# Transformer layer: self-attention, differential cross-attention, routed and shared experts

A Trainium2 kernel in Tile, and a series of changes to it. Each change is traced through the code, then its result is given.

The first phase walks over ticks. Each batch contributes attention, normalisation and routing steps at fixed tick offsets, sixteen ticks after the batch before it, and leaves its rows in the DRAM tiles `xp`, `acc` and `x2T_d`. The second phase walks over slots: it picks up to `CAP` tokens per expert, gathers them, runs pairs of experts and adds their results into `acc`. The generator `shared` computes the shared expert in blocks of `TB` tokens, one step per `next`, and `keep` copies each half block into `ys[k]`; from slot `END` on, `finish` adds the parts, computes their statistics and returns the closure that normalises the rows and writes them out. The `InOrder` wrappers `pe`, `dve`, `act` and `pool` keep the instructions issued through them on the tensor, vector, scalar and gpsimd engines in code order, while tracked accesses and pool slots order everything else.

## The inputs

The reference program's inputs, by name, type and shape:

~~~text
x: float32 [32, 256, 256]
ctx_1024: float32 [32, 120, 256]
L0_attn_qkv_w: float32 [256, 768]
L0_attn_qkv_b: float32 [768]
L0_attn_out_w: float32 [256, 256]
L0_attn_out_b: float32 [256]
L0_xattn_in_proj_weight: float32 [768, 256]
L0_xattn_in_proj_bias: float32 [768]
L0_xattn_out_proj_weight: float32 [256, 256]
L0_xattn_out_proj_bias: float32 [256]
L0_xattn_lambda_q1: float32 [8]
L0_xattn_lambda_k1: float32 [8]
L0_xattn_lambda_q2: float32 [8]
L0_xattn_lambda_k2: float32 [8]
L0_ffn_router_weight: float32 [64, 256]
L0_ffn_expert_bias: float32 [64]
L0_ffn_w1: float32 [64, 256, 128]
L0_ffn_w2: float32 [64, 128, 256]
L0_ffn_sw1: float32 [512, 256]
L0_ffn_sw2: float32 [256, 512]
~~~

## The kernel

This version passes the check below. Parts that the changes do not touch are left out, as marked.

~~~python
import math
from contextlib import ExitStack
import numpy as np
import concourse.bass as bass
import concourse.tile as tile
from concourse import mybir
from concourse.masks import make_identity
from concourse._compat import with_exitstack
F32 = mybir.dt.float32
I32 = mybir.dt.int32
AF = mybir.ActivationFunctionType
ALU = mybir.AluOpType
AX = mybir.AxisListType
PSUM = bass.MemoryType.PSUM
P = 128
D = 256
H = 16
HD = 16
PW = 32
NE = 64
TOPK = 6
CAP = 96
F = 128
SF = 512
LN_EPS = 1e-5
LAMBDA_INIT = 0.8 - 0.6 * math.exp(-0.3 * 0)
LOW = -1.0e30
LOWER = -3.0e38
XPW = D + NE
# ... lines 30 to 53 left out
):
    nc = tc.nc
    B, T, _ = x.shape
    S = cond.shape[1]
    NI = T // P
    NT = B * T
    assert T == 2 * P and S <= P
    const = ctx.enter_context(tc.tile_pool(name="const", bufs=1))
    dram = ctx.enter_context(tc.tile_pool(name="dram", bufs=1, space=bass.MemoryType.DRAM))
    xp = dram.tile([NT + CAP, XPW], F32, name="xp")
    acc = [dram.tile([NT + CAP, D], F32, name=f"acc{n}") for n in range(2)]
    x2T_d = dram.tile([D, NT], F32, name="x2T_d")
    ident = const.tile([P, P], F32, name="ident")
    make_identity(nc, ident)
    def weights(src, name, pool=const):
        k, m = src.shape
        t = pool.tile([P, k // P, m], F32, name=name)
        nc.sync.dma_start(out=t, in_=src.rearrange("(c p) m -> p c m", p=P))
        return t
    def row(src, name):
        n = src.shape[0]
        t = const.tile([P, n], F32, name=name)
        nc.scalar.dma_start(out=t, in_=src.unsqueeze(0).to_broadcast([P, n]))
        return t
    w_qkv = weights(qkv_w, "w_qkv")
    b_qk = row(qkv_b[: 2 * D], "b_qk")
    cosr = const.tile([P, NI, HD], F32, name="cosr")
    sinr = const.tile([P, NI, HD], F32, name="sinr")
# ... lines 82 to 93 left out
    bv = const.tile([P, 2, D // P], F32, name="bv")
    nc.scalar.dma_start(out=bv[:, 0, :], in_=qkv_b[2 * D :].rearrange("(c p) -> p c", p=P))
    nc.scalar.dma_start(out=bv[:, 1, :], in_=xin_b[2 * D :].rearrange("(c p) -> p c", p=P))
    mhalf = const.tile([P, 4], F32, name="mhalf")
    nc.gpsimd.memset(mhalf, -0.5)
    rank_i = const.tile([P, NT // P], I32, name="rank_i")
    nc.gpsimd.iota(rank_i, pattern=[[-P, NT // P]], base=NT, channel_multiplier=-1)
    rank = const.tile([P, NT // P], F32, name="rank")
    nc.vector.tensor_copy(rank, rank_i)
    slot_i = const.tile([P, 1], I32, name="slot_i")
    nc.gpsimd.iota(slot_i, pattern=[[0, 1]], base=0, channel_multiplier=1)
    slot_f = const.tile([P, 1], F32, name="slot_f")
    nc.vector.tensor_copy(slot_f, slot_i)
    zero = const.tile([P, XPW], F32, name="zero")
    nc.gpsimd.memset(zero, 0.0)
    nc.scalar.dma_start(out=xp[NT : NT + CAP, :], in_=zero[:CAP])
    for a in acc:
        nc.scalar.dma_start(out=a[NT : NT + CAP, :], in_=zero[:CAP, :D])
    lam_v = const.tile([P, 4, HD // 2], F32, name="lam_v")
    for n, v in enumerate(lams):
        nc.scalar.dma_start(out=lam_v[:, n, :], in_=v.unsqueeze(0).to_broadcast([P, HD // 2]))
    lam_p = const.tile([P, 2, HD // 2], F32, name="lam_p")
    lam_q = lam_v.rearrange("p (a b) d -> p a b d", b=2)
    nc.vector.tensor_mul(lam_p, lam_q[:, :, 0, :], lam_q[:, :, 1, :])
    lam_s = const.tile([P, 2], F32, name="lam_s")
    nc.vector.tensor_reduce(lam_s, lam_p, AX.X, ALU.add)
    lam_e = const.tile([P, 2], F32, name="lam_e")
    nc.scalar.activation(lam_e, lam_s, AF.Exp)
    lam = const.tile([P, 1], F32, name="lam")
    nc.vector.tensor_sub(lam, lam_e[:, 0:1], lam_e[:, 1:2])
    nc.vector.tensor_scalar(lam, lam, LAMBDA_INIT, 1.0 - LAMBDA_INIT, ALU.add, ALU.mult)
    coef = const.tile([P, 2, H], F32, name="coef")
    nc.vector.memset(coef[:, 0, :], 1.0 - LAMBDA_INIT)
    nc.vector.tensor_copy(coef[:, 1, :], lam.to_broadcast([P, H]))
    with (
        tc.tile_pool(name="bps", bufs=1, space=PSUM) as bps,
        tc.tile_pool(name="bsb", bufs=1) as bsb,
    ):
        for n, (w, b) in enumerate(((w_out, b_out), (w_xout, b_xout))):
            ps = bps.tile([P, D], F32, name=f"bps{n}")
            for c in range(D // P):
                nc.tensor.matmul(
                    ps,
                    lhsT=bv[:, n, c : c + 1].to_broadcast([P, P]),
                    rhs=w[:, c, :],
                    start=(c == 0),
                    stop=(c == D // P - 1),
                )
            if n == 0:
                nc.vector.tensor_add(b, ps, b)
            else:
                more = bsb.tile([P, D], F32, name="more")
                nc.vector.tensor_sub(lam, coef[:, 0, 0:1], coef[:, 1, 0:1])
                nc.vector.tensor_scalar(more, ps, lam, None, ALU.mult)
                nc.vector.tensor_add(b, more, b)
    class InOrder:
        def __init__(self, engine):
            self.engine, self.last = engine, None
        def __getattr__(self, name):
            f = getattr(self.engine, name)
            def call(*args, **kwargs):
                ins = f(*args, **kwargs)
                if self.last is not None:
                    tc.add_manual_dep(
                        ins.ins,
                        self.last.name,
                        mybir.DependencyInfo(
                            mybir.DependencyClass.NoSync, mybir.DependencyReason.DATA
                        ),
                        reason="program order",
                    )
                self.last = ins.ins
                return ins
            return call
    pe, dve, act, pool = (InOrder(e) for e in (nc.tensor, nc.vector, nc.scalar, nc.gpsimd))
    ffn = ctx.enter_context(tc.tile_pool(name="ffn", bufs=2))
    scp = ctx.enter_context(tc.tile_pool(name="scp", bufs=2, space=PSUM))
    trp = ctx.enter_context(tc.tile_pool(name="trp", bufs=4, space=PSUM))
    def bank():
        return trp.tile([P, 512], F32, tag="tr", name="tr")
    GROUP = 4
    NR = CAP // 8
    found = [const.tile([P, CAP + GROUP * P], F32, name=f"found{n}") for n in range(2)]
    nc.gpsimd.memset(found[0], 0.0)
    def best_round(step, dst, src):
        n, out = divmod(step, 2)
        if out == 0:
            dve.max(dst[:, 8 * n : 8 * n + 8], src)
        elif n < NR - 1:
            dve.match_replace(
                out=src,
                in_to_replace=dst[:, 8 * n : 8 * n + 8],
                in_values=src,
                imm_value=-1.0,
            )
    TB = min(512, NT)
    NQ = TB // P
    NBLK = NT // TB
    ys, whole = {}, set()
    def shared(ypool):
        def load(k):
            t = ffn.tile([P, D // P, TB], F32, tag="x2T", name="x2T")
            nc.sync.dma_start(
                out=t,
                in_=x2T_d[:, k * TB : (k + 1) * TB].rearrange("(c p) t -> p c t", p=P),
            )
            return t
        def gelu(hp, gT):
            act.activation(gT, hp[:, :, :TB], AF.Gelu_apprx_tanh)
        def keep(k, q2, ps):
            if q2 == 0:
                ys[k] = ypool().tile([P, NQ, D], F32, tag="y", name="y")
            act.copy(ys[k][:, 2 * q2 : 2 * q2 + 2, :], ps)
            if 2 * q2 + 2 == NQ:
                whole.add(k)
        before = None
        loaded = {0: load(0)}
        gTs = {}
        for k in range(NBLK + 1):
            for f2 in range(2):
                if k == NBLK:
                    continue
                if f2 == 1 and k + 1 < NBLK:
                    loaded[k + 1] = load(k + 1)
                if before:
                    before()
                hp = scp.tile([P, 2, 512], F32, tag="sc", name="h")
                for f in range(2):
                    f0 = (2 * f2 + f) * P
                    for c in range(D // P):
                        pe.matmul(
                            hp[:, f, :TB],
                            lhsT=w_s1[:, c, f0 : f0 + P],
# ... lines 227 to 230 left out
                gT = gTs[k, f2] = ffn.tile([P, 2, TB], F32, tag="gT", name="gT", bufs=4)
                before = lambda hp=hp, gT=gT: gelu(hp, gT)
                yield
            for q2 in range(NQ // 2):
                if k == 0:
                    continue
# ... lines 237 to 239 left out
                for q in range(2):
                    for f in range(SF // P):
                        pe.matmul(
                            ps[:, q, :],
                            lhsT=gTs[k - 1, f // 2][
                                :, f % 2, (2 * q2 + q) * P : (2 * q2 + q + 1) * P
                            ],
                            rhs=w_s2[:, f, :],
                            start=(f == 0),
                            stop=(f == SF // P - 1),
                        )
                before = lambda k=k, q2=q2, ps=ps: keep(k - 1, q2, ps)
                yield
        before()
        yield
    with ExitStack() as one:
        pads = one.enter_context(tc.tile_pool(name="pads", bufs=1))
        wk = one.enter_context(tc.tile_pool(name="wk", bufs=2))
        small = one.enter_context(tc.tile_pool(name="small", bufs=2))
        hs = HD // 2
        TICKS = 16
        def padded(shape, name, n, ones=()):
            out = []
            for i in range(n):
                t = pads.tile(shape, F32, name=f"{name}{i}")
                nc.gpsimd.memset(t, 0.0)
                for view in ones:
                    nc.vector.memset(view(t), 1.0)
                out.append(t)
            return out
        c0, c1 = slice(HD, HD + 1), slice(HD + 1, HD + 2)
        pad_qk = padded([P, NI, 2, H, PW], "pad_qk", 2, [lambda t: t[:, :, 1, :, c0]])
        pad_v = padded([P, NI, H, PW], "pad_v", 2, [lambda t: t[:, :, :, c0]])
        pad_xq = padded([P, NI, H, PW], "pad_xq", 2)
        pad_xk = padded(
            [P, 2, H, PW], "pad_xk", 1, [lambda t: t[:, 0, :, c0], lambda t: t[:, 1, :, c1]]
        )
        pad_xv = padded([P, H, PW], "pad_xv", 2, [lambda t: t[:, :, c0]])
        all_vals = []
        for i in range(2):
            t = pads.tile([P, NI, NE + 8], F32, name=f"vals{i}")
            nc.vector.memset(t, LOW)
            all_vals.append(t)
        plan = {}
        def both(v):
            return v.unsqueeze(1).to_broadcast([P, NI, v.shape[1]])
        class Batch:
            def __init__(self, b):
                self.b = b
                self.qk, self.v, self.xq, self.xk, self.xv, self.vals = (
                    p[b % len(p)] for p in (pad_qk, pad_v, pad_xq, pad_xk, pad_xv, all_vals)
                )
                self.ps = {}
                self.t = {}
                self.m1, self.e1, self.m2, self.e2 = 0, 10, 40, 50
                for tick, part, f, *args in self.steps():
                    plan.setdefault((TICKS * b + tick, part), []).append((f, args))
            def steps(self):
                b = self.b
                out = [
                    (-19, "pre", self.load),
                    (-14, "mm", self.transpose, "xT", lambda: self.xt),
                    (-13, "pre", self.moved, "xT"),
                    (-13, "mm", self.project_qk, 0),
                    (-12, "pre", self.rotate, 0),
                    (-11, "mm", self.project_qk, 1),
                    (-10, "pre", self.rotate, 1),
                    (-10, "pre", self.bias_x),
                    (-9, "mm", self.project_v),
                    (-8, "pre", self.put_v),
                    (-6, "mm", self.heads, "kT", 0, lambda i: self.qk[:, i, 1]),
                    (-6, "mm", self.heads, "kT", 1, lambda i: self.qk[:, i, 1]),
                    (-5, "pre", self.heads_moved, "kT", 0),
                    (-5, "pre", self.heads_moved, "kT", 1),
                    (-4, "mm", self.heads, "qT", 0, lambda i: self.qk[:, i, 0]),
                    (-4, "mm", self.heads, "qT", 1, lambda i: self.qk[:, i, 0]),
                    (-3, "pre", self.heads_moved, "qT", 0),
                    (-3, "pre", self.heads_moved, "qT", 1),
                    (6, "mm", self.heads, "qT", 0, lambda i: self.qk[:, i, 0]),
                    (7, "pre", self.heads_moved, "qT", 0),
                    (8, "mm", self.heads, "qT", 1, lambda i: self.qk[:, i, 0]),
                    (9, "pre", self.heads_moved, "qT", 1),
                    (12, "av", self.values, 0),
# ... lines 323 to 330 left out
                    (21, "pre", self.weigh, 1),
                    (22, "mm", self.transpose, "aT", lambda: self.at),
                    (24, "pre", self.moved, "aT"),
                    (25, "mm", self.project, "aT", "o", w_out),
                    (26, "pre", self.residual_1),
                    (26, "post", self.stats, 1),
                    (27, "post", self.normalise, 1),
                    (29, "mm", self.transpose, "x1T", lambda: self.x1),
                    (31, "pre", self.moved, "x1T"),
                    (31, "mm", self.project, "x1T", "q", w_xin[:, :, :D]),
                    (32, "pre", self.put_q),
                    (32, "pre", self.bias_x1),
                    (34, "mm", self.heads, "yT", 0, lambda i: self.xq[:, i]),
                    (35, "pre", self.heads_moved, "yT", 0),
                    (36, "mm", self.heads, "yT", 1, lambda i: self.xq[:, i]),
                    (37, "pre", self.heads_moved, "yT", 1),
                    (21, "mm", self.cond_transpose),
# ... lines 348 to 353 left out
                    (30, "pre", self.keys_moved, 1),
                    (46, "mm", self.heads, "yT", 0, lambda i: self.xq[:, i]),
                    (48, "pre", self.heads_moved, "yT", 0),
                    (48, "mm", self.heads, "yT", 1, lambda i: self.xq[:, i]),
                    (49, "pre", self.heads_moved, "yT", 1),
                    (52, "av", self.xvalues, 0),
# ... lines 360 to 369 left out
                    (63, "pre", self.xweigh, 1),
                    (64, "mm", self.transpose, "bT", lambda: self.at),
                    (65, "pre", self.moved, "bT"),
                    (65, "mm", self.project, "bT", "o", w_xout),
                    (66, "pre", self.residual_2),
                    (66, "post", self.stats, 2),
                    (67, "post", self.normalise, 2),
                    (68, "mm", self.transpose, "x2T", lambda: self.xpt),
                    (70, "pre", self.moved, "x2T"),
                    (70, "pre", self.store),
# ... lines 380 to 388 left out
                ]
                if b % GROUP == GROUP - 1 and b < B - 1:
                    out += [(83 + n, "post", self.merge, n) for n in range(2 * NR)]
                return out
            def transpose(self, key, src):
                src = src()
                ps = self.ps[key] = bank().rearrange("p (c t) -> p c t", c=D // P)
                for i in range(NI):
                    for c in range(D // P):
                        pe.transpose(
                            ps[:, c, i * P : (i + 1) * P], src[:, i, c * P : (c + 1) * P], ident
                        )
            def moved(self, key):
                t = self.t[key] = wk.tile([P, D // P, T], F32, tag="T2", name="T2", bufs=3)
                act.copy(t, self.ps.pop(key))
            def heads(self, key, gg, pad):
                ps = self.ps[key, gg] = bank().rearrange("p (g t) -> p g t", g=2)
                for g in range(2):
                    for i in range(NI):
                        h0 = 4 * (2 * gg + g)
                        pe.transpose(
                            ps[:, g, i * P : (i + 1) * P],
                            pad(i)[:, h0 : h0 + 4, :].rearrange("p h w -> p (h w)"),
                            ident,
                        )
            def heads_moved(self, key, gg):
                tag = "kT" if key == "kT" else "qT"
                t = self.t[key, gg] = wk.tile(
                    [P, 2, T], F32, tag=tag, name=tag, bufs=4 if tag == "kT" else 8
                )
                act.copy(t, self.ps.pop((key, gg)))
# ... lines 420 to 431 left out
            def stats(self, n):
                r = self.x1 if n == 1 else self.xpt
                st = small.tile([P, NI, 6], F32, tag="st", name="st")
                self.mv = small.tile([P, NI, 2], F32, tag="mv", name="mv")
                for i in range(NI):
                    dve.bn_stats(st[:, i, :], r[:, i, :D])
                    dve.bn_aggr(self.mv[:, i, :], st[:, i, :])
                rs = small.tile([P, NI], F32, tag="rs", name="rs")
                pool.tensor_scalar(rs, self.mv[:, :, 1], LN_EPS, None, ALU.add)
                self.rstd = small.tile([P, NI], F32, tag="rstd", name="rstd")
                pool.tensor_tensor(self.rstd, rs, mhalf[:, :NI], ALU.pow)
            def normalise(self, n):
                r = self.x1 if n == 1 else self.xpt
                for i in range(NI):
                    dve.tensor_scalar(
                        r[:, i, :D],
                        r[:, i, :D],
                        self.mv[:, i, 0:1],
                        self.rstd[:, i : i + 1],
                        ALU.subtract,
                        ALU.mult,
                    )
            def load(self):
                self.xt = wk.tile([P, NI, D], F32, tag="xt", name="xt", bufs=3)
                nc.sync.dma_start(out=self.xt, in_=x[self.b].rearrange("(i p) d -> p i d", p=P))
            def project_qk(self, i):
                ps = self.ps["qk", i] = bank()
                for c in range(D // P):
                    pe.matmul(
                        ps,
                        lhsT=self.t["xT"][:, c, i * P : (i + 1) * P],
                        rhs=w_qkv[:, c, : 2 * D],
                        start=(c == 0),
                        stop=(c == D // P - 1),
                    )
            def project_v(self):
                self.project("xT", "v", w_qkv[:, :, 2 * D :])
            def rotate(self, i):
                if i == 0:
                    pool.memset(self.qk[:, :, 0, :, c0], 0.0)
                qkb = wk.tile([P, 2 * H, HD], F32, tag="qkb", name="qkb")
# ... lines 473 to 475 left out
                rc = wk.tile([P, 2 * H, HD], F32, tag="rc", name="rc", bufs=1)
# ... lines 477 to 483 left out
            def bias_x(self):
                pool.tensor_add(self.xt, self.xt, both(b_out))
            def put_v(self):
                act.copy(
                    self.v[:, :, :, :HD].rearrange("p i h d -> p (i h) d"),
                    self.ps.pop("v").rearrange("p i (h d) -> p (i h) d", h=H),
                )
            def cond_transpose(self):
                ct = wk.tile([S, D], F32, tag="ct", name="ct")
                nc.sync.dma_start(out=ct, in_=cond[self.b])
                ps = self.ps["c"] = bank().rearrange("p (c t) -> p c t", c=2)
                for c in range(D // P):
                    pe.transpose(ps[:, c, :S], ct[:, c * P : (c + 1) * P], ident[:S, :S])
            def cond_moved(self):
                t = self.t["c"] = wk.tile([P, D // P, S], F32, tag="cT", name="cT", bufs=1)
                act.copy(t, self.ps.pop("c")[:, :, :S])
            def cond_project(self):
                kv = self.ps["kv"] = bank()
                for c in range(D // P):
                    pe.matmul(
                        kv[:S, :],
                        lhsT=self.t["c"][:, c, :],
                        rhs=w_xin[:, c, D:],
                        start=(c == 0),
                        stop=(c == D // P - 1),
                    )
            def put_kv(self):
                kvh = self.ps.pop("kv")[:S, :].rearrange("p (a h d) -> p a h d", a=2, h=H)
                bk = b_xqk[:S, D:].rearrange("p (h d) -> p h d", h=H)
                for s in range(2):
                    cols = slice(s * hs, (s + 1) * hs)
                    dve.tensor_add(self.xk[:S, s, :, cols], kvh[:, 0, :, cols], bk[:, :, cols])
                act.copy(self.xv[:S, :, :HD], kvh[:, 1])
            def keys_transpose(self, gg):
                ps = self.ps["k2", gg] = bank().rearrange("p (g t) -> p g t", g=4)
                for g2 in range(2):
                    for s in range(2):
                        h0 = 4 * (2 * gg + g2)
                        pe.transpose(
                            ps[:, 2 * g2 + s, :S],
                            self.xk[:S, s, h0 : h0 + 4, :].rearrange("p h w -> p (h w)"),
                            ident[:S, :S],
                        )
            def keys_moved(self, gg):
                if gg == 0:
                    self.kT2 = wk.tile([P, 4, 2, S], F32, tag="kT2", name="kT2")
                act.copy(
                    self.kT2[:, 2 * gg : 2 * gg + 2].rearrange("p g s k -> p (g s) k"),
                    self.ps.pop(("k2", gg))[:, :, :S],
                )
            def maxima(self, k):
                cross = k >= self.m2
                g, j0 = divmod(2 * (k - (self.m2 if cross else self.m1)), 4)
                sc = scp.tile([P, 2, 512], F32, tag="sc", name="sc")
# ... lines 538 to 554 left out
                def read():
                    h0 = 4 * g + j0
                    if cross:
                        dve.tensor_reduce(
                            self.xq[:, :, h0 : h0 + 2, HD : HD + 2].rearrange(
                                "p i h s -> p h i s"
                            ),
                            sc[:, :, : NI * 2 * S].rearrange(
                                "p h (i s k) -> p h i s k", i=NI, s=2
                            ),
                            AX.X,
                            ALU.max,
                            negate=True,
                        )
                    else:
                        dve.tensor_reduce(
                            self.qk[:, :, 0, h0 : h0 + 2, HD].rearrange("p i h -> p h i"),
                            sc.rearrange("p h (i k) -> p h i k", i=NI),
                            AX.X,
                            ALU.max,
                            negate=True,
                        )
                return mms, read
            def weights(self, k):
# ... lines 579 to 581 left out
                sc = scp.tile([P, 2, 512], F32, tag="sc", name="sc")
# ... lines 583 to 593 left out
                def read():
                    pt = wk.tile([P, 2, 512], F32, tag="pt", name="pt", bufs=4)
                    scale = 1.0 / math.sqrt(hs) if cross else HD**-0.5
                    act.activation(pt[:n], sc[:n], AF.Exp, scale=scale)
                    self.t["pt", g, j0] = pt
                return mms, read
            def values(self, g):
                gg, g2 = divmod(g, 2)
                if g2 == 0:
                    self.ps["av"] = trp.tile([P, 2, T], F32, tag="tr", name="av")
# ... lines 604 to 613 left out
            def values_moved(self, gg):
                ot = self.t["ot", gg] = wk.tile([P, 2, T], F32, tag="ot", name="ot", bufs=6)
                act.copy(ot, self.ps.pop("av"))
            def back(self, i):
                ps = self.ps["b", i] = bank()
                for g in range(4):
                    pe.transpose(
                        ps[:, g * P : (g + 1) * P],
                        self.t["ot", g // 2][:, g % 2, i * P : (i + 1) * P],
                        ident,
                    )
            def weigh(self, i):
                if i == 0:
                    self.at = wk.tile([P, NI, D], F32, tag="at", name="at")
                pw = self.ps.pop(("b", i)).rearrange("p (h w) -> p h w", h=H)
                rd = small.tile([P, H], F32, tag="rd", name="rd")
                dve.reciprocal(rd, pw[:, :, HD])
                dve.tensor_mul(
                    self.at[:, i, :].rearrange("p (h d) -> p h d", h=H),
                    pw[:, :, :HD],
                    rd.unsqueeze(2).to_broadcast([P, H, HD]),
                )
            def residual_1(self):
                self.x1 = wk.tile([P, NI, D], F32, tag="x1", name="x1", bufs=3)
                dve.tensor_add(self.x1, self.ps.pop("o"), self.xt)
            def put_q(self):
                ps = self.ps.pop("q")
                pool.memset(self.xq[:, :, :, HD : HD + 2], 0.0)
                for i in range(NI):
                    dve.tensor_add(
                        self.xq[:, i, :, :HD],
                        ps[:, i, :].rearrange("p (h d) -> p h d", h=H),
                        b_xqk[:, :D].rearrange("p (h d) -> p h d", h=H),
                    )
            def bias_x1(self):
                pool.tensor_add(self.x1, self.x1, both(b_xout))
            def xvalues(self, g):
                av = self.ps["av"] = trp.tile([P, 2, T], F32, tag="tr", name="av")
# ... lines 652 to 661 left out
            def xvalues_moved(self, g):
                ot = self.t["ot", g] = wk.tile([P, 2, T], F32, tag="ot", name="ot", bufs=6)
                act.copy(ot, self.ps.pop("av"))
            def xback(self, i):
                for s in range(2):
                    ps = self.ps["xb", s] = bank()
                    for g in range(4):
                        pe.transpose(
                            ps[:, g * P : (g + 1) * P],
                            self.t["ot", g][:, s, i * P : (i + 1) * P],
                            ident,
                        )
            def xweigh(self, i):
                if i == 0:
                    self.at = wk.tile([P, NI, D], F32, tag="at", name="at")
                rd = small.tile([P, 2, H], F32, tag="rd2", name="rd2")
                parts = wk.tile([P, 2, D], F32, tag="parts", name="parts", bufs=1)
                for s in range(2):
# ... lines 680 to 686 left out
                    )
                pool.tensor_sub(self.at[:, i, :], parts[:, 0, :], parts[:, 1, :])
            def residual_2(self):
                self.xpt = wk.tile([P, NI, XPW], F32, tag="xpt", name="xpt")
                dve.tensor_add(self.xpt[:, :, :D], self.ps.pop("o"), self.x1)
            def router(self):
                lg = self.ps["lg"] = bank()[:, : NI * NE].rearrange("p (i e) -> p i e", i=NI)
                srcT = self.t.pop("x2T")
                for i in range(NI):
                    for c in range(D // P):
                        pe.matmul(
                            lg[:, i, :],
                            lhsT=srcT[:, c, i * P : (i + 1) * P],
# ... lines 700 to 703 left out
            def sigmoid(self):
                self.sg = small.tile([P, NI, NE], F32, tag="sg", name="sg")
                act.activation(self.sg, self.ps.pop("lg"), AF.Exp, scale=-1.0)
            def route(self, n):
                sg, vl = self.sg, self.vals
                if n == 0:
                    dve.tensor_scalar(sg, sg, 1.0, None, ALU.add)
                    dve.reciprocal(sg, sg)
                elif n == 1:
                    dve.tensor_add(vl[:, :, :NE], sg, both(b_expert))
                    self.best = small.tile([P, NI, 8], F32, tag="best", name="best")
# ... lines 715 to 717 left out
                elif n == 2:
                    rest = small.tile([P, NI, NE + 8], F32, tag="rest", name="rest")
# ... lines 720 to 726 left out
                    sel = self.sel = small.tile([P, NI, NE], F32, tag="sel", name="sel")
                    dve.tensor_tensor(sel, vl[:, :, :NE], rest[:, :, :NE], ALU.not_equal)
                    kt = self.kt = small.tile([P, NI, NE], F32, tag="kt", name="kt")
                    own = rank[:, NI * self.b : NI * (self.b + 1)]
                    pool.tensor_mul(kt, sel, own.unsqueeze(2).to_broadcast([P, NI, NE]))
                elif n == 3:
                    dve.tensor_mul(sg, sg, self.sel)
                else:
                    tot = small.tile([P, NI], F32, tag="tot", name="tot")
                    dve.tensor_reduce(tot, sg, AX.X, ALU.add)
                    dve.tensor_scalar(tot, tot, 1e-20, None, ALU.add)
                    dve.reciprocal(tot, tot)
                    dve.tensor_mul(
                        self.xpt[:, :, D:], sg, tot.unsqueeze(2).to_broadcast([P, NI, NE])
                    )
                    nc.sync.dma_start(
                        out=xp[self.b * T : (self.b + 1) * T, :].rearrange(
                            "(i p) d -> p i d", p=P
# ... lines 745 to 747 left out
            def ranks(self):
                kps = self.ps["k"] = bank()[:, :P]
                pe.transpose(kps, self.kt.rearrange("p i e -> p (i e)"), ident)
            def ranks_moved(self):
                m, n = divmod(self.b, GROUP)
                at = CAP + n * P
                act.copy(found[m % 2][:, at : at + P], self.ps.pop("k"))
            def merge(self, n):
                m = self.b // GROUP
                best_round(n, found[(m + 1) % 2], found[m % 2])
            def store(self):
                cols = slice(self.b * T, (self.b + 1) * T)
                nc.sync.dma_start(
                    out=x2T_d[:, cols].rearrange("(c p) t -> p c t", p=P), in_=self.t["x2T"]
                )
                nc.sync.dma_start(
                    out=acc[0][cols, :].rearrange("(i p) d -> p i d", p=P),
                    in_=self.xpt[:, :, :D],
                )
                nc.sync.dma_start(
                    out=acc[1][cols, :].rearrange("(i p) d -> p i d", p=P),
                    in_=zero[:, :D].unsqueeze(1).to_broadcast([P, NI, D]),
                )
        batches = [Batch(b) for b in range(B)]
        ypools = []
        pieces = shared(lambda: ypools[0])
        def run(tick, part):
            for f, args in plan.pop((tick, part), ()):
                f(*args)
        for tick in range(min(plan)[0], max(plan)[0] + 1):
            run(tick, "pre")
            pairs = []
            for bt in batches:
                k = tick - TICKS * bt.b
                if bt.m1 <= k < bt.m1 + 8 or bt.m2 <= k < bt.m2 + 8:
                    pairs.append(bt.maxima(k))
                if bt.e1 <= k < bt.e1 + 8 or bt.e2 <= k < bt.e2 + 8:
                    pairs.append(bt.weights(k))
            for n in range(2):
                for mms, _ in pairs:
                    for dst, lhsT, rhs in mms[2 * n : 2 * n + 2]:
                        pe.matmul(dst, lhsT=lhsT, rhs=rhs, start=True, stop=True)
            for _, read in pairs:
                read()
            run(tick, "av")
            run(tick, "mm")
            if tick - TICKS * (B - 1) in (60, 64, 67, 71):
                next(pieces)
            run(tick, "post")
        assert not plan
    with ExitStack() as two:
        ypool = two.enter_context(tc.tile_pool(name="ypool", bufs=NBLK))
        ypools.append(ypool)
        wpool = two.enter_context(tc.tile_pool(name="wpool", bufs=1))
        ew = two.enter_context(tc.tile_pool(name="ew", bufs=2))
        wk = two.enter_context(tc.tile_pool(name="wk2", bufs=2))
        small = two.enter_context(tc.tile_pool(name="small2", bufs=3))
        m = B // GROUP
        half = found[m % 2]
        for n in range(2 * NR):
            best_round(n, half, found[(m - 1) % 2])
        merged = wpool.tile([NE, 2 * CAP], F32, name="merged")
        first = wpool.tile([NE, CAP], F32, name="first")
        nc.sync.dma_start(out=merged[:, CAP:], in_=half[NE:, :CAP])
        dve.tensor_copy(merged[:, :CAP], half[:NE, :CAP])
        for n in range(2 * NR):
            best_round(n, first, merged)
        EG = 4
        AHEAD = 8
        START = 10
        idx = wpool.tile([CAP, NE], I32, name="idx")
        def find():
            fps = bank()
            pe.transpose(fps[:CAP, :NE], first, ident[:NE, :NE])
            empty = wpool.tile([CAP, NE], F32, name="empty")
            dve.tensor_scalar(
                empty, fps[:CAP, :NE], 0.0, slot_f[:CAP, :], ALU.is_equal, ALU.mult
            )
            token = wpool.tile([CAP, NE], F32, name="token")
            dve.tensor_scalar(token, fps[:CAP, :NE], -1.0, float(NT), ALU.mult, ALU.add)
            dve.tensor_add(idx, token, empty)
        def gather(e):
            xs = wk.tile([CAP, XPW], F32, tag="xs", name="xs", bufs=AHEAD + 4)
            pool.indirect_dma_start(
                out=xs,
                out_offset=None,
                in_=xp[:, :],
                in_offset=bass.IndirectOffsetOnAxis(ap=idx[:, e : e + 1], axis=0),
            )
            return xs
        def expert_weights(eg):
            es = slice(eg * EG, (eg + 1) * EG)
            w1t = ew.tile([P, EG, D // P, F], F32, tag="w1t", name="w1t")
            nc.sync.dma_start(out=w1t, in_=w1[es].rearrange("e (c p) f -> p e c f", p=P))
            w2t = ew.tile([P, EG, D], F32, tag="w2t", name="w2t")
            nc.sync.dma_start(out=w2t, in_=w2[es].rearrange("e p d -> p e d"))
            return w1t, w2t
        class Pair:
            def __init__(self, n):
                self.es = (2 * n, 2 * n + 1)
            def turn(self):
                self.ps = bank()[:, : 4 * CAP].rearrange("p (e c t) -> p e c t", e=2, c=2)
                for k, e in enumerate(self.es):
                    for c in range(D // P):
                        pe.transpose(
                            self.ps[:, k, c, :],
                            gathered[e][:, c * P : (c + 1) * P],
                            ident[:CAP, :CAP],
                        )
            def turned(self):
                self.xsT = wk.tile([P, 2, D // P, CAP], F32, tag="xsT", name="xsT")
                dve.tensor_copy(self.xsT, self.ps)
            def up(self):
                self.ps = bank()[:, : 2 * CAP].rearrange("p (e t) -> p e t", e=2)
                for k, e in enumerate(self.es):
                    for c in range(D // P):
                        pe.matmul(
                            self.ps[:, k, :],
                            lhsT=weights_of[e // EG][0][:, e % EG, c, :],
# ... lines 867 to 870 left out
            def gelu(self):
                self.hT = wk.tile([P, 2, CAP], F32, tag="hT", name="hT")
                act.activation(self.hT, self.ps, AF.Gelu_apprx_tanh)
            def down(self):
                self.ps = bank()[:CAP].rearrange("p (e d) -> p e d", e=2)
                for k, e in enumerate(self.es):
                    pe.matmul(
                        self.ps[:, k, :],
                        lhsT=self.hT[:, k, :],
                        rhs=weights_of[e // EG][1][:, e % EG, :],
                        start=True,
                        stop=True,
                    )
            def scatter(self):
                ye = wk.tile([CAP, 2, D], F32, tag="ye", name="ye", bufs=3)
                for k, e in enumerate(self.es):
# ... lines 887 to 892 left out
                    )
                    pool.indirect_dma_start(
                        out=acc[k][:, :],
                        out_offset=bass.IndirectOffsetOnAxis(ap=idx[:, e : e + 1], axis=0),
                        in_=ye[:, k, :],
                        in_offset=None,
                        compute_op=ALU.add,
                    )
        flat = out.flatten_outer_dims()
        def fetch(k):
            rows = slice(k * TB, (k + 1) * TB)
            sums = []
            for n in range(2):
                a = wk.tile([P, NQ, D], F32, tag=f"a{n}", name=f"a{n}")
                nc.sync.dma_start(out=a, in_=acc[n][rows, :].rearrange("(q p) d -> p q d", p=P))
                sums.append(a)
            return sums
        def finish(k, sums):
            y = ys[k]
            pool.tensor_add(sums[0], sums[0], sums[1])
            dve.tensor_add(y, y, sums[0])
            st = small.tile([P, NQ, 6], F32, tag="st", name="st")
            mv = small.tile([P, NQ, 2], F32, tag="mv", name="mv")
            for q in range(NQ):
                dve.bn_stats(st[:, q, :], y[:, q, :])
                dve.bn_aggr(mv[:, q, :], st[:, q, :])
            rs = small.tile([P, NQ], F32, tag="rs", name="rs")
            pool.tensor_scalar(rs, mv[:, :, 1], LN_EPS, None, ALU.add)
            rstd = small.tile([P, NQ], F32, tag="rstd", name="rstd")
            pool.tensor_tensor(rstd, rs, mhalf[:, :NQ], ALU.pow)
            off = small.tile([P, NQ], F32, tag="off", name="off")
            pool.tensor_tensor(off, mv[:, :, 0], rstd, ALU.mult)
            pool.tensor_scalar(off, off, -1.0, None, ALU.mult)
            o = wk.tile([P, NQ, D], F32, tag="o", name="o")
            def put():
                for q in range(NQ):
                    act.activation(
                        o[:, q, :],
                        y[:, q, :],
                        AF.Identity,
                        scale=rstd[:, q : q + 1],
                        bias=off[:, q : q + 1],
                    )
                rows = slice(k * TB, (k + 1) * TB)
                nc.sync.dma_start(out=flat[rows, :].rearrange("(q p) d -> p q d", p=P), in_=o)
            return put
        NP = NE // 2
        pairs = [Pair(n) for n in range(NP)]
        gathered, weights_of = {}, {}
        END = START + NP + 3
        puts, sums, done = [], {}, 0
        slot = 0
        more = True
        while more or done < NBLK or puts:
            n = slot - START
# ... lines 948 to 957 left out
                    weights_of[eg] = expert_weights(eg)
            if slot == START - 3:
                find()
                for e in range(AHEAD):
                    gathered[e] = gather(e)
            if slot >= END:
                for k in range(done, min(done + 2, NBLK)):
                    if k not in sums:
                        sums[k] = fetch(k)
                if done in whole:
                    puts.append(finish(done, sums[done]))
                    done += 1
            more = next(pieces, "end") != "end" if more else False
            if 0 <= n < NP:
                pairs[n].turn()
                for e in range(2 * n + AHEAD, min(2 * n + AHEAD + 2, NE)):
                    gathered[e] = gather(e)
            if 0 <= n - 1 < NP:
                pairs[n - 1].up()
            if 0 <= n - 2 < NP:
                pairs[n - 2].down()
                if n % 2 == 1 and (n - 2) // 2 + 2 < NE // EG:
                    eg = (n - 2) // 2 + 2
                    weights_of[eg] = expert_weights(eg)
            slot += 1
def _rotary(seq):
    freqs = np.power(
        np.float32(10000.0), np.arange(0, HD, 2, dtype=np.float32) / np.float32(HD)
    ).astype(np.float32)
    angles = (np.arange(seq, dtype=np.float32)[:, None] * freqs[None, :]).astype(np.float64)
    return [np.repeat(f(angles).astype(np.float32), 2, axis=1) for f in (np.cos, np.sin)]
def kernel(**inputs):
# ... lines 990 to 1019 left out
    for name, v in named.items():
        v = np.ascontiguousarray(v)
        arrays[f"in_{name}"] = v
        aps[name] = nc.dram_tensor(
            f"in_{name}", v.shape, mybir.dt.from_np(v.dtype), kind="ExternalInput"
        ).ap()
    out = nc.dram_tensor("out_0", a["x"].shape, F32, kind="ExternalOutput").ap()
# ... lines 1027 to 1032 left out
~~~

## The check

Each version is built for the chip and then run in the instruction-level simulator with its race detector on. The run must end, and the outputs must be finite and agree with the reference within bounds. A version can fail by a data race (a PSUM bank conflict among them), a semaphore race, a deadlock, NaN or inf, wrong values, a read of memory that it has not written, or a refusal by the build. The simulator fills memory that was never written with NaN and refuses most reads of bytes that still belong to an earlier tile. Tile gives a tile its slot at its first write; tiles of one tag take their slots in the order in which the code first writes them, while other ready work may be reordered; a deadlock over slots is found when the kernel is built.

## Change 1, to the kernel above

~~~diff
--- before.py
+++ after.py
@@ -769,8 +769,6 @@
                     in_=zero[:, :D].unsqueeze(1).to_broadcast([P, NI, D]),
                 )
         batches = [Batch(b) for b in range(B)]
-        ypools = []
-        pieces = shared(lambda: ypools[0])
         def run(tick, part):
             for f, args in plan.pop((tick, part), ()):
                 f(*args)
@@ -791,17 +789,15 @@
                 read()
             run(tick, "av")
             run(tick, "mm")
-            if tick - TICKS * (B - 1) in (60, 64, 67, 71):
-                next(pieces)
             run(tick, "post")
         assert not plan
     with ExitStack() as two:
         ypool = two.enter_context(tc.tile_pool(name="ypool", bufs=NBLK))
-        ypools.append(ypool)
         wpool = two.enter_context(tc.tile_pool(name="wpool", bufs=1))
         ew = two.enter_context(tc.tile_pool(name="ew", bufs=2))
         wk = two.enter_context(tc.tile_pool(name="wk2", bufs=2))
         small = two.enter_context(tc.tile_pool(name="small2", bufs=3))
+        pieces = shared(lambda: ypool)
         m = B // GROUP
         half = found[m % 2]
         for n in range(2 * NR):
~~~

The change removes the four early next(pieces) calls from the first phase, drops ypools, and creates pieces in the second phase with ypool passed directly. Two things are to be checked: whether every block k enters whole before finish reads ys[k], and whether the gelu and keep steps now issued from slot 0 fit the program order of act and the slots of scp and ffn without a circular wait.

`keep` adds a block to `whole` only when `2 * q2 + 2 == NQ`. With `TB` at 512, `NQ` is 4, so this is the call with `q2` = 1, after both `act.copy` calls have filled two quarters each. `finish` stands under `if done in whole:`, so its read of `y` follows both copies in the code and is ordered after them by the tracked accesses. The generator yields 4 · `NBLK` + 1 times, its last step runs the final `before()`, and `more` keeps the loop going until then. Every block therefore enters `whole`.

Each result in PSUM is read by `before` in the following step, so the two `scp` slots turn over step by step. `x2T` has two slots: `load(k + 1)` follows the last matmuls on block k - 1. `gT` has four: the `gelu` calls of block k + 2 follow the `q2` steps that read block k. Each slot's last reader precedes the next tile's first write in the code. `InOrder` keeps that same order on each engine, so no circle of waits can form.

Verdict: it passes the check.

Result: the version passed the check.

## Change 2, to the kernel above

~~~diff
--- before.py
+++ after.py
@@ -791,8 +791,6 @@
                 read()
             run(tick, "av")
             run(tick, "mm")
-            if tick - TICKS * (B - 1) in (60, 64, 67, 71):
-                next(pieces)
             run(tick, "post")
         assert not plan
     with ExitStack() as two:
@@ -802,6 +800,7 @@
         ew = two.enter_context(tc.tile_pool(name="ew", bufs=2))
         wk = two.enter_context(tc.tile_pool(name="wk2", bufs=2))
         small = two.enter_context(tc.tile_pool(name="small2", bufs=3))
+        pieces = shared(lambda: ypool)
         m = B // GROUP
         half = found[m % 2]
         for n in range(2 * NR):
~~~

The change removes the four next(pieces) calls from the first phase and rebinds pieces in the second phase to a new shared generator that uses ypool. Two things are to be checked: whether the first generator, never advanced, leaves no instruction or entry in ys, and whether the new one, started at slot 0, completes each block before finish reads ys[k].

`shared` contains `yield`, so calling it in the first phase only builds a generator object. Even `loaded = {0: load(0)}` waits for the first `next`. The tick loop no longer calls `next`, and the one remaining call, `next(pieces, "end")`, stands after `pieces = shared(lambda: ypool)`. The first object is dropped unstarted: it issues no transfer, and `ys` and `whole` are still empty when the second one begins.

The new generator takes one step per slot. Iteration 0 has two steps and each later full one has four, so, for every block but the last, `keep(j, 0)` runs in step 4j + 6 and `keep(j, 1)` in the step after it. Only the latter adds j to `whole`. At slot `END` = 45, 45 steps have run, which is enough for blocks 0 to 9; for a block that is not complete, `if done in whole:` is false in that slot and `finish` is not issued. `more` holds the loop until the last `before()`, and `ypool` has `NBLK` slots, so every `ys[k]` keeps its own space until it is read.

Verdict: it passes the check.

Result: the version passed the check.

## Change 3, on top of change 2

~~~diff
--- before.py
+++ after.py
@@ -800,7 +800,6 @@
         ew = two.enter_context(tc.tile_pool(name="ew", bufs=2))
         wk = two.enter_context(tc.tile_pool(name="wk2", bufs=2))
         small = two.enter_context(tc.tile_pool(name="small2", bufs=3))
-        pieces = shared(lambda: ypool)
         m = B // GROUP
         half = found[m % 2]
         for n in range(2 * NR):
~~~

The change removes the second-phase assignment to pieces, so the while loop advances the generator created in the first phase with ypools[0]. Two things are to be checked: whether ypools holds ypool before keep first calls ypool(), and whether the generator, first advanced after the pools of one are closed, uses only pools that are still open.

`ypools.append(ypool)` stands directly after `ypool` is opened, ahead of the `while` loop. The generator reaches `ypools[0]` only through `ypool()` inside `keep` when `q2 == 0`. Iteration 0 has two steps; iteration 1 sets the first `keep` in step 5, and that call runs in step 6, which is slot 5. The list has held the pool since before slot 0, so the lookup finds it.

The object is built in the first phase, but its body starts at the first `next(pieces, "end")`, after the `one` block has closed, so it holds no tile from that block. Its tiles `x2T` and `gT` come from `ffn` and `hp` comes from `scp`, both entered on `ctx` and open for the whole kernel; `x2T_d` belongs to `dram`, also on `ctx`. `pads` and the first `wk` and `small` are not used by the printed body. `finish` still waits for `whole`, which gains a block only at the second `act.copy`, so each tile is fully written when it is read.

Verdict: it passes the check.

Result: the version passed the check.

## Change 4, to the kernel above

~~~diff
--- before.py
+++ after.py
@@ -297,7 +297,7 @@
             def steps(self):
                 b = self.b
                 out = [
-                    (-19, "pre", self.load),
+                    (-26, "pre", self.load),
                     (-14, "mm", self.transpose, "xT", lambda: self.xt),
                     (-13, "pre", self.moved, "xT"),
                     (-13, "mm", self.project_qk, 0),
~~~

The change moves each batch's load of xt seven ticks earlier, from -19 to -26. Two things are to be checked: whether a load that finds all three xt slots taken can wait for residual_1 of batch b - 3 without holding back anything residual_1 depends on, and whether the other nc.sync transfers, such as that of ct, can proceed while it waits.

The load of batch b now stands at tick 16b - 26, and `residual_1` of batch b - 3 at 16(b - 3) + 26 = 16b - 22. `xt` has three slots, so from the fourth batch on the load waits for that read. `residual_1` needs the `project` result of tick 16b - 23 and an `xt` loaded long before. The first reader of the new tile is `transpose` at 16b - 14, then `bias_x` at 16b - 10. No instruction on `pe`, `dve`, `act` or `pool` up to `residual_1` depends on the waiting load, so the slot is freed and the circle never closes.

`nc.sync` has no `InOrder` wrapper, so no edge of that kind ties other transfers to the waiting load, and ready work may pass it. The `ct` transfer of batch b - 3 stands at 16b - 27, ahead of the load; that of batch b - 2 stands at 16b - 11, after the release. `store` of batch b - 6 shares tick 16b - 26 but was entered in `plan` earlier. The tick loop starts at `min(plan)[0]`, so tick -26 of batch 0 is run.

Verdict: it passes the check.

Result: the version passed the check.
